# A change to a kernel

A Trainium2 kernel in raw Bass. Each change is traced through the code before it is run; then its result is given, and at the end why.

## The kernel

This version passes the check below. Parts that the changes do not touch are left out, as marked.

~~~python
from contextlib import ExitStack
import numpy as np
import concourse.bass as bass
from concourse import mybir
F32 = mybir.dt.float32
BF16 = mybir.dt.bfloat16
F16 = mybir.dt.float16
I32 = mybir.dt.int32
ALU = mybir.AluOpType
ACT = mybir.ActivationFunctionType
AXX = mybir.AxisListType.X
PE = mybir.EngineType.PE
DVE = mybir.EngineType.DVE
SP = mybir.EngineType.SP
P = 128
B = 64
G = 4
GS = 8
BK = 16
WIN = 8
BIG = 3.0e38
def bc(ap, shape):
    return ap.to_broadcast(shape)
class Link:
    def __init__(self, eng, sem):
        self.eng, self.sem, self.base, self.n = eng, sem, 0, 0
    def __call__(self, ins):
        self.n += 1
        ins.then_inc(self.sem, 1)
        self.eng.wait_ge(self.sem, self.base + self.n)
    def loop(self, start, it, per):
        self.base, self.n = it * per + start, 0
def upto(it, par, k=1):
    return it * (2 * k) + k * (par + 1)
def tiles(it, par):
    return bass.ds(it * (2 * G) + par * G, G)
class Env:
    pass
# ... lines 39 to 44 stand in the diff
def banks(nc, st, name, shape):
    size = int(np.prod(shape[1:]))
    full = -(-size // BANK) * BANK
    t = st.enter_context(nc.psum_tensor(name, [P, full], F32))
    v = t[0:shape[0], 0:size]
    if len(shape) == 3:
        v = v.rearrange("p (a b) -> p a b", a=shape[1])
    return v
def masks(nc, E, sb, s_mask):
    E.ones = sb("ones", [P, P], F32)
    E.ident = sb("ident", [P, P], F32)
    E.identb = sb("identb", [P, P], BF16)
    E.identh = sb("identh", [P, P], F16)
    E.notafter = sb("notafter", [P, P], F16)
    E.fold = sb("fold", [P, 2, B], F16)
    E.twoI = sb("twoI", [B, 2, B], F32)
    E.lane_i = sb("lane_i", [P, 2], I32)
    E.lane = sb("lane", [P, 1], F32)
    E.iotab = sb("iotab", [P, B], BF16)
    E.after = sb("after", [P, P], F32)
    E.iota_i = sb("iota_i", [P, E.NPX], I32)
    E.iota = sb("iota", [P, E.NPX], F32)
def masks_pool(nc, pool, E, s_ones, s_mask):
    nc.gpsimd.memset(E.ones[:, :], 1.0).then_inc(s_ones, 1)
    pool.wait_ge(s_ones, 1)
    for out, cmp, way in ((E.ident, ALU.is_equal, 1), (E.after, ALU.is_gt, -1)):
        nc.gpsimd.affine_select(out=out[:, :], in_=E.ones[:, :], pattern=[[-way, P]], compare_op=cmp, fill=0.0,
                                base=0, channel_multiplier=way)
    nc.gpsimd.iota(E.lane_i[:, 0:1], pattern=[[0, 1]], base=0, channel_multiplier=1)
    nc.gpsimd.iota(E.iota_i[:, :], pattern=[[1, E.NPX]], base=0, channel_multiplier=0).then_inc(s_mask, 1)
# ... lines 75 to 79 left out
        self.ohT = sb(n + "_ohT", [P, 2, GS, P], F16)
        self.tab = sb(n + "_tab", [P, 2, GS + 1, B], F16)
        self.M = sb(n + "_M", [P, GS, P], F16)
        self.tmp = sb(n + "_tmp", [P, GS, B], F32)
# ... lines 84 to 100 left out
def nth(it, par, k=1):
    return it * 2 + par + k
def group(it, par, ahead=0):
    return bass.ds(it * (2 * GS) + (par + ahead) * GS, GS)
def onehot(nc, E, out, part, tile0, n=B):
    return nc.vector.tensor_tensor(out, bc(E.iota[:, None, 0:n], [P, G, n]),
                                   bc(part[:, bass.ds(tile0, G)][:, :, None], [P, G, n]), ALU.is_equal)
def rank_line_in(nc, sp, R, lines, it, par):
    sp.wait_ge(R.ohT_ready, nth(it, par, 1))
    sp.dma_start(R.line[:, par], bc(lines[:, group(it, par, 2), :], [P, GS, P])).then_inc(R.line_in[par], 16)
def rank_first_lines(nc, sp, R, lines):
    for par in (0, 1):
        sp.dma_start(R.line[:, par], bc(lines[:, par * GS:(par + 1) * GS, :], [P, GS, P])).then_inc(R.line_in[par], 16)
def rank_onehots(nc, E, R, keys, tiles_, par):
    nc.vector.tensor_tensor(R.ohhi[:, par], bc(E.iotab[:, None, None, :], [P, GS, 2, B]),
                            bc(keys[:, 0, tiles_][:, :, None, None], [P, GS, 2, B]), ALU.is_equal)
    nc.vector.tensor_tensor(R.ohlo[:, par], bc(E.iotab[:, None, :], [P, GS, B]),
                            bc(keys[:, 1, tiles_][:, :, None], [P, GS, B]), ALU.is_equal).then_inc(R.oh_ready, 1)
def rank_onehots_turned(nc, dve, E, R, par, loaded):
    dve.wait_ge(R.line_in[par], loaded)
    nc.vector.tensor_scalar(R.ohT[:, par], R.line[:, par], E.lane[:, 0:1], None, ALU.is_equal).then_inc(R.ohT_ready, 1)
def rank_tensor_counts(nc, R, par):
    for i in range(GS):
        nc.tensor.matmul(R.psP[par][:, i:, :], R.ohhi[:, par, i].rearrange("p k c -> p (k c)"),
                         bc(R.ohlo[:, par, i, None, :], [P, GS - i, B]), start=(i == 0), stop=False)
def rank_tensor_base(nc, E, R, par):
    nc.tensor.matmul(R.psP[par][:, :, :], E.fold[:, :, :].rearrange("p k c -> p (k c)"), bc(R.tab[:, 1 - par, GS, None, :], [P, GS, B]),
                     start=False, stop=True).then_inc(R.sums_ready, 1)
def rank_tensor_same(nc, E, R, par):
    for q in (0, GS // 2):
        nc.tensor.matmul(R.psE[:, q:q + GS // 2, :], E.identh[:, :], bc(E.notafter[:, None, :], [P, GS // 2, P]),
                         start=True, stop=False)
        for j in range(q, q + GS // 2):
            last = nc.tensor.matmul(R.psE[:, j, :], R.ohT[0:B, par, j, :], R.ohT[0:B, par, j, :], start=False,
                                    stop=(j == q + GS // 2 - 1))
    last.then_inc(R.same_ready, 1)
def rank_tensor_start(nc, pe, E, R, T0):
    nc.tensor.matmul(R.psP[1][:, GS - 1, :], E.twoI[:, :, :].rearrange("p k c -> p (k c)"), T0, start=True, stop=True).then_inc(R.sums_ready, 1)
    pe.wait_ge(R.oh_ready, 1)
    rank_tensor_counts(nc, R, 0)
    pe.wait_ge(R.tab_ready, 1)
# ... lines 142 to 148 stand in the diff
    rank_tensor_base(nc, E, R, 1 - par)
    pe.wait_ge(R.M_ready, nth(it, par, 1))
    pe.wait_ge(R.look_free, nth(it, par, 1))
    for j in range(GS):
        nc.tensor.matmul(R.psL[:, j, :], R.ohT[:, par, j, :], R.tab[:, par, j, :], start=(j == 0), stop=False)
# ... lines 154 to 159 stand in the diff
    act.wait_ge(R.sums_ready, 1)
    nc.scalar.activation(R.tab[:, 1, GS], R.psP[1][:, GS - 1, :], ACT.Copy).then_inc(R.high_ready, 1)
def rank_scalar_high(nc, act, R, par, sums):
    act.wait_ge(R.sums_ready, sums)
    nc.scalar.activation(R.tab[:, par, 1:], R.psP[par][:, :, :], ACT.Copy)
    nc.scalar.activation(R.tab[:, par, 0], R.tab[:, 1 - par, GS], ACT.Copy).then_inc(R.high_ready, 1)
# ... lines 166 to 172 left out
def rank_vector_start(nc, dve, E, R, keys):
    dve.sem_inc(R.look_free, 1)
    for par in (0, 1):
# ... lines 176 to 182 left out
def rank_rows(nc, dve, E, R, keys, link, it, par, NT, scattered, padoff=None):
    rank_rest(nc, dve, R, 1 - par, nth(it, par, 2 + 1))
    dve.wait_ge(R.look_ready, nth(it, par, 1))
    nc.vector.tensor_tensor(R.tmp[:, :, :], R.psL[:, :, :], R.ohlo[:, par], ALU.mult).then_inc(R.look_free, 1)
    dve.wait_ge(R.look_free, nth(it, par, 2))
    rank_onehots(nc, E, R, keys, group(it, par, 2), par)
    rank_onehots_turned(nc, dve, E, R, par, 16 * it + 32)
    link(nc.vector.tensor_reduce(R.posf[:, :], R.tmp[:, :, :], AXX, ALU.add))
    if padoff is not None:
        link(nc.vector.tensor_tensor(R.posi[:, 0], R.posf[:, :], padoff[:, group(it, par)], ALU.add))
    else:
        link(nc.vector.tensor_copy(R.posi[:, 0], R.posf[:, :]))
    link(nc.vector.tensor_scalar(R.posi[:, 1], R.posi[:, 0], 127, None, ALU.bitwise_and))
    link(nc.vector.tensor_scalar(R.posi[:, 2], R.posi[:, 0], 7, None, ALU.arith_shift_right))
    dve.wait_ge(scattered[par], 128 * it + 64)
    nc.vector.scalar_tensor_tensor(R.row[:, par], R.posi[:, 1], float(NT), R.posi[:, 2],
                                   ALU.mult, ALU.add).then_inc(R.row_ready, 1)
def lines_tensor(nc, E, part, ps):
    Q = part.shape[1] // 4
    for c in range(4):
        ins = nc.tensor.matmul(ps[0:Q, c * P:(c + 1) * P], part[:, c * Q:(c + 1) * Q], E.ident[:, :], start=True, stop=True)
# ... lines 204 to 206 left out
def onehot_twice(nc, E, out, part):
    return nc.vector.tensor_tensor(out, bc(E.iota[:, None, None, 0:B], [P, G, 2, B]),
                                   bc(part[:, :, None, None], [P, G, 2, B]), ALU.is_equal)
def look_up(nc, out, ohT, A, C, b):
    nc.tensor.matmul(out, ohT, A[:, bass.ds(b, 1), :], start=True, stop=False)
    return nc.tensor.matmul(out, ohT[0:B], C[:, bass.ds(b, 1), :], start=False, stop=True)
# ... lines 213 to 218 left out
def histogram_vector(nc, dve, E, H, hi, lo):
    def group(it, par):
        dve.wait_ge(H.counted, upto(it, par))
        for k, part in enumerate((hi, lo)):
            last = nc.vector.tensor_tensor(H.oh[:, par, k], bc(E.iota[:, None, 0:B], [P, G, B]),
                                           bc(part[:, tiles(it, par)][:, :, None], [P, G, B]), ALU.is_equal)
        last.then_inc(H.oh_ready, 1)
    with dve.Fori(0, H.n // (2 * G)) as it:
        for par in (0, 1):
# ... lines 228 to 231 left out
        for par in (0, 1):
# ... lines 233 to 240 left out
        self.oh = sb(n + "_hoh", [P, 2, 2, G, B], BF16)
        self.zero = sb(n + "_hzero", [P, B], BF16)
# ... lines 243 to 255 left out
def base_vector(nc, dve, E, H, link, T0, blk):
# ... lines 257 to 285 left out
        self.psT = ps("P_psT", [1, 2 * BANK], F32)
# ... lines 287 to 290 left out
def pairs_vector(nc, dve, E, H, Q, link):
    start = E.T0D[:, :].rearrange("p (q n) -> p q n", n=BK)
    count = H.c[:, 0].rearrange("p (q n) -> p q n", n=BK)
    first, last, n, end, sh, step = (Q.f[:, k] for k in (1, 2, 3, 4, 5, 6))
# ... lines 295 to 309 left out
    for q in range(4):
        ins = nc.vector.tensor_scalar(Q.M[:, q], E.iota[0:B, :], end[:, q:q + 1], None, ALU.is_ge)
# ... lines 312 to 315 left out
    psB, psT = (v.rearrange("p (a c) -> p a c", a=2)[:, :, 0:half] for v in (Q.psB, Q.psT))
    iota = E.iota[0:1, :].rearrange("p (a c) -> p a c", a=2)
# ... lines 318 to 329 left out
def pairs_tensor(nc, pe, E, H, Q):
# ... lines 331 to 335 left out
    for k in (0, 1):
        cut = slice(k * BANK, k * BANK + half)
        for q in range(4):
            M = Q.M[:, q, k * half:(k + 1) * half]
            nc.tensor.matmul(Q.psB[:, cut], E.ones[0:B, 0:1], M, start=(q == 0), stop=(q == 3))
        for q in range(4):
            M = Q.M[:, q, k * half:(k + 1) * half]
            ins = nc.tensor.matmul(Q.psT[:, cut], Q.f[:, 6, q:q + 1], M, start=(q == 0), stop=(q == 3))
    ins.then_inc(Q.list_ready, 1)
NC = 7
def load_nodes(sp, dst, x, N, sem):
    full = N // B
# ... lines 348 to 363 left out
def phase_nodes0(nc, E, a, sem):
    N, NB = E.N, E.NB
    CW = NC * B
    with ExitStack() as st:
        def tmp(name, shape, dt):
            return st.enter_context(nc.sbuf_tensor(name, shape, dt))
        def pst(name, shape, dt):
            return banks(nc, st, name, shape)
        TW = 2 * B + B + 4
# ... lines 373 to 380 left out
        rest = tmp("n0_rest", [P, NC, TW], F32)
        bd = tmp("n0_bd", [B, 4, B], F32)
        M = tmp("n0_M", [B, 68], F32)
# ... lines 384 to 386 left out
        psT = pst("n0_psT", [B, CW], F32)
        psKV = pst("n0_psKV", [P, 8, 2 * B], F32)
        psQ = pst("n0_psQ", [P, NC, 68], F32)
        s_in, s_x, s_zero, s_link, s_var, s_sd, s_w, s_wc, s_M, s_q = (
            sem("n0_" + n) for n in ("in", "x", "zero", "link", "var", "sd", "w", "wc", "M", "q"))
        s_h, s_hs, s_T, s_Tc, s_tab, s_t1, s_rest, s_t2, s_third = (
            sem("n0_" + n) for n in ("h", "hs", "T", "Tc", "tab", "t1", "rest", "t2", "third"))
        s_taken = sem("n0_taken")
        H, D = 4, 16
# ... lines 396 to 426 left out
                def transposed():
                    nc.vector.tensor_copy(hT2[:, :, :, :], bc(psT[:, :].rearrange("p (j c) -> p j c", c=B)[:, :, None, :],
                                                              [B, NC, 2, B])).then_inc(s_Tc, 1)
# ... lines 430 to 497 left out
def phase_sort_src(nc, E, sem):
    NT, EF = E.NT, E.EF
    with ExitStack() as st:
        def tmp(name, shape, dt):
            return st.enter_context(nc.sbuf_tensor(name, shape, dt))
        def pst(name, shape, dt):
            return banks(nc, st, name, shape)
        sd = tmp("sd", [P, NT, E.RD], F32)
        KL = tmp("KL", [P, 2, NT + 2 * GS], F32)
        hiS = tmp("hiS", [P, NT + 2 * GS], F32)
        keyS, loS = KL[:, 0], KL[:, 1]
        pad = tmp("pad", [P, NT], F32)
        keys = tmp("keysS", [P, 2, NT + 2 * GS], BF16)
        n = NT // (2 * GS)
        Q = (NT + 2 * GS) // 4
        with ExitStack() as st2:
# ... lines 514 to 517 left out
            s_sd, s_link, s_hi, s_flat, s_copied, s_lines = (
# ... lines 519 to 555 left out
        R = Rank(nc, tmp, pst, sem, "RS")
        lineD = tmp("lineD", [P, 2, GS, P], BF16)
        ohDT = tmp("ohDT", [P, 2, GS, P], BF16)
        pay = tmp("payS", [P, 2, GS, E.RS], F32)
        psKV = pst("psKV", [P, GS, 2 * B], F32)
        s_ohDT, s_kv, s_pay, s_key, s_link, s_taken, s_taken2 = (
            sem("es_" + k) for k in ("ohDT", "kv", "pay", "key", "link", "taken", "taken2"))
        s_lineD = [sem("es_lineD0"), sem("es_lineD1")]
        with nc.Block() as block:
            @block.sync
            def _(sp):
                def lines(tiles_, par):
                    sp.dma_start(lineD[:, par], bc(E.line_dst[:, tiles_, :], [P, GS, P])).then_inc(s_lineD[par], 16)
                rank_first_lines(nc, sp, R, E.line_src)
                for par in (0, 1):
                    lines(slice(par * GS, (par + 1) * GS), par)
                with sp.Fori(0, n) as it:
                    for par in (0, 1):
                        rank_line_in(nc, sp, R, E.line_src, it, par)
                        sp.wait_ge(s_ohDT, nth(it, par, 1))
                        lines(group(it, par, 2), par)
                for par in (0, 1):
                    sp.wait_ge(R.line_in[par], 16 * n + 16)
                    sp.wait_ge(s_lineD[par], 16 * n + 16)
            @block.tensor
            def _(pe):
                rank_tensor_start(nc, pe, E, R, E.T0S[:, :])
# ... lines 583 to 599 stand in the diff
                rank_scalar_high(nc, act, R, 0, 2)
# ... lines 601 to 610 stand in the diff
                link = Link(dve, s_link)
                dve.sem_inc(s_pay, 1)
                def turned(par, loaded):
                    dve.wait_ge(s_lineD[par], loaded)
                    nc.vector.tensor_scalar(ohDT[:, par], lineD[:, par], E.lane[:, 0:1], None, ALU.is_equal).then_inc(s_ohDT, 1)
                rank_vector_start(nc, dve, E, R, keys)
                turned(0, 16)
                turned(1, 16)
# ... lines 619 to 625 stand in the diff
                            last = nc.vector.tensor_tensor(
                                pay[:, par, :, k * B:(k + 1) * B].rearrange("p t (h j) -> p t h j", h=4),
                                psKV[:, :, k * B:(k + 1) * B].rearrange("p t (h j) -> p t h j", h=4),
# ... lines 629 to 635 stand in the diff
                limit = pool.to_reg(P * NT - 1)
                with pool.Fori(0, n) as it:
                    for par in (0, 1):
                        pool.wait_ge(R.row_ready, nth(it, par, 1))
                        pool.wait_ge(s_key, nth(it, par, 1))
                        pool.wait_ge(s_pay, nth(it, par, 2))
                        pool.sem_inc(s_taken2, 1)
                        for j in range(GS):
                            nc.gpsimd.indirect_dma_start(
                                out=E.ss_rows, out_offset=bass.IndirectOffsetOnAxis(ap=R.row[:, par, j:j + 1], axis=0),
                                in_=pay[:, par, j, :], in_offset=None,
                                bounds_check=limit, oob_is_err=False).then_inc(E.scatS[par], 16)
                for par in (0, 1):
                    pool.wait_ge(E.scatS[par], 128 * n + 64)
U = 4
FAR = 1.0e30
def phase_logits0(nc, E, sem):
    NT, RS, H = E.NT, E.RS, 4
    with ExitStack() as st:
        def tmp(name, shape, dt):
# ... lines 656 to 751 stand in the diff
    with ExitStack() as st:
        def tmp(name, shape, dt=F32):
            return st.enter_context(nc.sbuf_tensor(n + name, shape, dt))
        def pst(name, shape):
            return banks(nc, st, n + name, shape)
        X = tmp("X", [Q, 4, H, P])
# ... lines 758 to 773 left out
        s_X, s_Xc, s_link, s_ends, s_E, s_carry, s_C, s_M, s_Mt, s_sub, s_exp = (
# ... lines 775 to 777 left out
        with nc.Block() as block:
# ... lines 779 to 813 left out
            def _(dve):
# ... lines 815 to 839 left out
                first, final = ends[:, 2], ends[:, 3]
# ... lines 841 to 858 left out
                link(nc.vector.tensor_scalar(Rup[:, :, :], Rup[:, :, :], FAR, -FAR, ALU.mult, ALU.add))
                link(nc.vector.tensor_scalar(Rdown[:, :, :], Rdown[:, :, :], FAR, -FAR, ALU.mult, ALU.add))
# ... lines 861 to 869 left out
                    v = lg[:, c * Q:(c + 1) * Q, 4 * k:4 * k + 4]
                    nc.vector.tensor_tensor(v, v, psMt[i % 2].rearrange("p (h q) -> p q h", h=4), ALU.subtract).then_inc(s_sub, 1)
            @block.scalar
            def _(act):
                act.wait_ge(s_sub, 4 * HX)
# ... lines 875 to 958 stand in the diff
    return v.rearrange("(c p) -> p c", p=p)
def phase_nodes1(nc, E, a, sem):
    N, NB = E.N, E.NB
    CW = NC * B
    H = 4
    H1 = 8
    with ExitStack() as st:
        def tmp(name, shape, dt=F32):
            return st.enter_context(nc.sbuf_tensor("n1_" + name, shape, dt))
        def pst(name, shape):
            return banks(nc, st, "n1_" + name, shape)
# ... lines 970 to 975 left out
        rows = tmp("rows", [1, 2, B])
# ... lines 977 to 992 left out
        psT = pst("psT", [B, CW])
        psA = pst("psA", [B, 2 * H1])
# ... lines 995 to 1003 left out
        with nc.Block() as block:
# ... lines 1005 to 1025 left out
            def _(pool):
                nc.gpsimd.memset(sel[:, :], 0.0).then_inc(s_zero, 1)
                pool.wait_ge(s_zero, 1)
                nc.gpsimd.affine_select(out=sel[:, :].rearrange("p (h j) -> p h j", h=H),
                                        in_=sel[:, :].rearrange("p (h j) -> p h j", h=H),
                                        pattern=[[-1, H], [0, B // H]], compare_op=ALU.not_equal, fill=1.0,
                                        base=-B, channel_multiplier=1).then_inc(s_zero, 1)
# ... lines 1033 to 1165 left out
def phase_gather1(nc, E, sem):
    NT, H, W = E.NT, 8, E.RH
    with ExitStack() as st:
        def tmp(name, shape, dt=F32):
            return st.enter_context(nc.sbuf_tensor("g1_" + name, shape, dt))
        g = tmp("g", [P, 2, G, W])
        idx = tmp("idx", [P, 2, G], I32)
        oh = tmp("oh", [P, 2, G, B])
        ohT = tmp("ohT", [B, 2, G, P])
        sum_ = tmp("sum", [P, G, H])
        psT = banks(nc, st, "g1_psT", [B, G, P])
# ... lines 1177 to 1179 left out
        s_oh, s_T, s_ohT, s_r, s_lg, s_link, s_free, s_taken, s_taken2 = (
# ... lines 1181 to 1183 left out
        with nc.Block() as block:
# ... lines 1185 to 1211 left out
            def _(pe):
                with pe.Fori(0, n) as it:
                    blocks = blocks_of(nc, PE, E.blkD, it, E.NB)
# ... lines 1215 to 1240 left out
                def onehots(tile0, par):
                    sl = bass.ds(tile0, G)
                    nc.vector.tensor_copy(idx[:, par], E.srcI[:, sl])
                    nc.vector.tensor_tensor(oh[:, par], bc(E.iota[:, None, 0:B], [P, G, B]),
                                            bc(E.loD[:, sl][:, :, None], [P, G, B]), ALU.is_equal).then_inc(s_oh, 1)
# ... lines 1246 to 1262 left out
    _, v = nc.values_load_multi_w_load_instructions(
        v, engines=[engine], min_val=0, max_val=most,
        skip_runtime_bounds_check_because="pairs_vector cuts them off at the last tile and bucket")
    return v
def phase_sum1(nc, E, sem):
    NT, H, W, V = E.NT, 8, E.RH, B + 1
# ... lines 1269 to 1271 left out
        def tmp(name, shape, dt=F32):
            return st.enter_context(nc.sbuf_tensor("a1_" + name, shape, dt))
        rows = E.rows1
        val = tmp("val", [P, UW, WIN, P])
        nodes_i = tmp("nodes_i", [P, BK * (E.NK + 1)], I32)
        nodes = tmp("nodes", [P, BK * (E.NK + 1)])
        zero = tmp("zero", [1, 4 * P], BF16)
        psA = [banks(nc, st, f"a1_ps{u}", [P, WIN, P]) for u in range(UW)]
        s_in = [sem(f"a1_in{u}") for u in range(UW)]
        s_val, s_sum, s_acc, s_zero, s_nodes, s_link = (
            sem("a1_" + k) for k in ("val", "sum", "acc", "zero", "nodes", "link"))
# ... lines 1283 to 1317 left out
                def values(window, u):
                    ts = pair_values(nc, DVE, E.pair_t[0:1, bass.ds(window, 1)].rearrange("p w j -> p (w j)"), NT - 1)
                    bs = pair_values(nc, DVE, E.pair_b[0:1, bass.ds(window, 1)].rearrange("p w j -> p (w j)"), E.NK)
                    dve.wait_ge(s_sum, window + 1)
                    for j in range(WIN):
                        t, b = ts[j], bs[j]
                        last = nc.vector.scalar_tensor_tensor(
                            val[:, u, j].rearrange("p (n h) -> p n h", h=H),
                            bc(nodes[:, bass.ds(b * BK, BK)][:, :, None], [P, BK, H]),
                            E.keyD[:, bass.ds(t, 1)],
                            bc(E.lg1[:, bass.ds(t, 1), :], [P, BK, H]), ALU.is_equal, ALU.mult)
                    last.then_inc(s_val, 1)
# ... lines 1330 to 1346 left out
    N, NB = E.N, E.NB
# ... lines 1348 to 1351 left out
        def tmp(name, shape, dt=F32):
            return st.enter_context(nc.sbuf_tensor("d_" + name, shape, dt))
        def pst(name, shape):
            return banks(nc, st, "d_" + name, shape)
# ... lines 1356 to 1451 left out
                def transposed(c):
                    pe.wait_ge(s_rec, c + 1)
                    for g in range(4):
                        pe.wait_ge(s_rbc, c * 4 + g + 1)
                        for k in range(KG):
                            for s in (0, 1):
                                last = nc.tensor.matmul(ps[2 + g % 2][s * B:(s + 1) * B, k * B:(k + 1) * B],
                                                        E.acc1[:, c * KC + g * KG + k, 0:B], byhead[:, s],
                                                        start=True, stop=True)
                        last.then_inc(s_Rb, 1)
# ... lines 1462 to 1584 left out
    N, NT, NT0 = E.N, E.NT, E.NT0
    with ExitStack() as st:
        def tmp(name, shape, dt):
            return st.enter_context(nc.sbuf_tensor(name, shape, dt))
        def pst(name, shape, dt):
            return banks(nc, st, name, shape)
        H = Hist(nc, tmp, pst, sem, "D", NT0)
        HS = Hist(nc, tmp, pst, sem, "S", NT0)
        Q = Pairs(nc, E, tmp, pst, sem)
        hiS = tmp("hiS0", [P, NT0], F32)
        loS = tmp("loS0_", [P, NT0], F32)
# ... lines 1596 to 1598 left out
        s_ones, s_mask, s_fill, s_in, s_dve, s_low = (sem(n) for n in
                                                      ("s_ones", "s_mask", "s_fill", "s_in", "s_dve", "s_low"))
        s_hz, s_w, s_attr = sem("s_hz"), sem("s_w"), sem("s_attr")
        full = P - 1
        last = E.E - full * NT0
# ... lines 1604 to 1680 left out
        def tmp(name, shape):
            return st.enter_context(nc.sbuf_tensor("e_" + name, shape, F32))
        U = tmp("U", [P, NT0 // G * P])
        at = tmp("at", [P, 2, NG * G * EF])
        atT = tmp("atT", [G * EF, 2, CW])
        ssp = tmp("ssp", [P, 2, CW])
        psT = [banks(nc, st, f"e_psT{k}", [G * EF, CW]) for k in (0, 1)]
        psN = [banks(nc, st, f"e_psN{k}", [P, CW]) for k in (0, 1)]
        psW = [banks(nc, st, f"e_psW{k}", [P, CW]) for k in (0, 1)]
        s_at, s_T, s_Tc, s_N, s_Nc, s_abs, s_exp, s_ln, s_ssp, s_W, s_Wc, s_b, s_link, s_taken = (
            sem("e_" + k) for k in ("at", "T", "Tc", "N", "Nc", "abs", "exp", "ln", "ssp", "W", "Wc", "b", "link", "taken"))
# ... lines 1692 to 1694 left out
        cuts = (slice(0, half * CW), slice(half * CW, n * CW))
        def two(it, par, k=0):
# ... lines 1697 to 1704 left out
                def transposed(par):
                    pe.sem_inc(s_taken, 1)
                    for q in range(NG):
                        last = nc.tensor.matmul(psT[par][:, q * P:(q + 1) * P], at[:, par, q * G * EF:(q + 1) * G * EF],
                                                E.ident[:, :], start=True, stop=True)
                    last.then_inc(s_T, 1)
# ... lines 1711 to 1787 left out
def phase_sort_dst(nc, E, sem):
    NT, NT0 = E.NT, E.NT0
    W = 2 * E.EF
    with ExitStack() as st:
        def tmp(name, shape, dt):
            return st.enter_context(nc.sbuf_tensor(name, shape, dt))
        def pst(name, shape, dt):
            return banks(nc, st, name, shape)
        n = NT0 // (2 * GS)
        Q = (NT0 + 2 * GS) // 4
        keys = tmp("keysD", [P, 2, NT0 + 2 * GS], BF16)
# ... lines 1799 to 1817 left out
        R = Rank(nc, tmp, pst, sem, "RD")
        pay = tmp("payD", [P, 2, GS, E.RD], F32)
        s_link, s_pay, s_taken = sem("s_linkD"), sem("s_payD"), sem("s_takenD")
# ... lines 1821 to 1872 left out
def build(nc, a, out, dbg=None):
    E = Env()
    E.N, E.E, E.EF = a["x"].shape[0], a["src"].shape[0], a["edge_attr_16"].shape[1]
    E.NB = -(-E.N // B)
    per = 2 * G * P
    E.NT0 = -(-E.E // per) * 2 * G
    most = (E.NT0 * P + E.NB * (P - 1)) // P
    E.NT = -(-most // (4 * G)) * 4 * G
    E.RD = 2 + 2 * E.EF
    E.RS = 2 * B + 2
    E.RH = B + 1 + 8
    E.NK = E.NB * (B // BK)
    E.NW = -(-(E.NT0 + E.NK) // (3 * WIN)) * 3
    E.NPX = (E.NW + 1) * WIN
    sdt = nc.dram_tensor("by_dst", (P, E.NT * E.RD), F32, kind="Internal").ap()
    E.sd = sdt
    sst = nc.dram_tensor("by_src", (P, E.NT * E.RS), F32, kind="Internal").ap()
    E.ss = sst
    E.ss_rows = sst.rearrange("p (t f) -> (p t) f", f=E.RS)
    E.line_edge, E.line_src, E.line_dst = (
        nc.dram_tensor(name, (1, t + 2 * GS, P), BF16, kind="Internal").ap()
        for name, t in (("line_edge", E.NT0), ("line_src", E.NT), ("line_dst", E.NT)))
    E.table1 = nc.dram_tensor("table1", (E.NB * B, E.RH), F32, kind="Internal").ap()
    E.hg = nc.dram_tensor("by_dst_h", (P, E.NT * E.RH), F32, kind="Internal").ap()
    E.sd_rows = sdt.rearrange("p (t f) -> (p t) f", f=E.RD)
    with ExitStack() as top:
        def sb(name, shape, dt):
            return top.enter_context(nc.sbuf_tensor(name, shape, dt))
        taken = []
        def sem(name):
            taken.append(nc.alloc_semaphore(name))
            return taken[-1]
        masks(nc, E, sb, None)
        E.T0D = sb("T0D", [B, B], F32)
        E.blkD = sb("blkD", [1, E.NT], I32)
        E.T0S = sb("T0S", [B, B], F32)
        E.blkS = sb("blkS", [1, E.NT], I32)
        E.loD = sb("loD", [P, E.NT + 2 * GS], F32)
        E.keyD = sb("keyD", [P, E.NT], F32)
        E.pair_t0 = sb("pair_t0", [1, E.NW + 1], I32)
        E.pair_b0 = sb("pair_b0", [1, E.NW + 1], I32)
        E.pair_t = sb("pair_t", [1, E.NW + 1, WIN], I32)
        E.pair_b = sb("pair_b", [1, E.NW + 1, WIN], I32)
        E.pair_at = sb("pair_at", [1, E.NW + 1, 2, WIN], I32)
        E.srcI = sb("srcI", [P, E.NT + G], I32)
        E.x1 = sb("x1", [B, E.NB, B], F32)
        E.ertab = sb("ertab", [B, E.NB, 8], F32)
        E.scatD = [sem("scatD0"), sem("scatD1")]
        E.scatS = [sem("scatS0"), sem("scatS1")]
        def hand_over():
            nc.clear_and_free_semaphores(taken)
            taken.clear()
            nc.all_engine_barrier()
        def stack(st):
            return lambda name, shape, dt: st.enter_context(nc.sbuf_tensor(name, shape, dt))
# ... lines 1928 to 1943 left out
        with ExitStack() as first:
# ... lines 1945 to 1947 left out
            E.qA = sb1("qA", [P, E.NB, B + 4], BF16)
            E.qC = sb1("qC", [B, E.NB, B + 4], BF16)
            with ExitStack() as st:
                E.kvA = stack(st)("kvA", [P, E.NB, 2 * B], BF16)
                E.kvC = stack(st)("kvC", [B, E.NB, 2 * B], BF16)
                phase_nodes0(nc, E, a, sem)
                phase_sort_src(nc, E, sem)
            hand_over()
            E.acc0 = sb1("acc0", [B + 4, E.NB * B], F32)
            with ExitStack() as st:
                sb2 = stack(st)
                E.lg0 = sb2("lg0", [P, E.NT + 2 * G, 4], F32)
# ... lines 1960 to 1966 stand in the diff
        with ExitStack() as second:
            sb1 = stack(second)
            E.rows1 = sb1("rows1", [P, 3, WIN, E.RH], F32)
            E.acc1 = sb1("acc1", [P, E.NK + WIN, B + 1], F32)
            with ExitStack() as st:
                E.lg1 = stack(st)("lg1", [P, E.NT + G, 8], F32)
                phase_gather1(nc, E, sem)
                phase_softmax(nc, E, sem, "m1_", E.lg1, E.keyD, 8, E.acc1[:, :, :])
# ... lines 1975 to 1993 left out
~~~

## The check

Each version is built for the chip and then run in the instruction-level simulator with its race detector on. The run must end, and the outputs must be finite and agree with the reference within bounds. A version can fail by a data race, a semaphore race, a deadlock, NaN or inf, wrong values, a read of memory that it has not written, or a refusal by the build. The simulator fills memory that was never written with NaN and refuses most reads of bytes that still belong to an earlier tile.

## Change 1, to the kernel above

~~~diff
--- before.py
+++ after.py
@@ -39,6 +39,11 @@
 def blocks_of(nc, engine, blk, it, NB, groups=2):
     _, v = nc.values_load_multi_w_load_instructions(
         blk[0:1, bass.ds(it * (groups * G), groups * G)], engines=[engine], min_val=0, max_val=NB - 1,
+        skip_runtime_bounds_check_because="base_vector cuts them off at the last block")
+    return v
+def eight_blocks(nc, engine, blk, g, NB):
+    _, v = nc.values_load_multi_w_load_instructions(
+        blk[0:1, bass.ds(g * GS, GS)], engines=[engine], min_val=0, max_val=NB - 1,
         skip_runtime_bounds_check_because="base_vector cuts them off at the last block")
     return v
 BANK = 512
@@ -142,7 +147,7 @@
     rank_tensor_base(nc, E, R, 0)
     pe.wait_ge(R.ohT_ready, 1)
     rank_tensor_same(nc, E, R, 0)
-def rank_tensor_group(nc, pe, E, R, it, par):
+def rank_tensor_group(nc, pe, E, R, it, par, between=None):
     pe.wait_ge(R.oh_ready, nth(it, par, 2))
     rank_tensor_counts(nc, R, 1 - par)
     pe.wait_ge(R.tab_ready, nth(it, par, 2))
@@ -154,6 +159,8 @@
     for j in range(GS):
         last = nc.tensor.matmul(R.psL[:, j, :], R.M[:, j, :], R.ohlo[:, par, j, :], start=False, stop=(j == GS - 1))
     last.then_inc(R.look_ready, 1)
+    if between is not None:
+        between()
     pe.wait_ge(R.ohT_ready, nth(it, par, 2))
     rank_tensor_same(nc, E, R, 1 - par)
 def rank_scalar_start(nc, act, R):
@@ -583,17 +590,17 @@
                 with pe.Fori(0, n) as it:
                     blocks = blocks_of(nc, PE, E.blkD, it, E.NB, 4)
                     for par in (0, 1):
-                        pe.wait_ge(s_ohDT, nth(it, par, 1))
-                        pe.wait_ge(s_pay, nth(it, par, 1))
-                        pe.sem_inc(s_taken, 1)
-                        for j in range(GS):
-                            nc.tensor.matmul(psKV[:, j], ohDT[:, par, j], E.kvA[:, bass.ds(blocks[par * GS + j], 1), :],
-                                             start=(j % 4 == 0), stop=False)
-                        for j in range(GS):
-                            last = nc.tensor.matmul(psKV[:, j], ohDT[0:B, par, j],
-                                                    E.kvC[:, bass.ds(blocks[par * GS + j], 1), :], start=False, stop=(j % 4 == 3))
-                        last.then_inc(s_kv, 1)
-                        rank_tensor_group(nc, pe, E, R, it, par)
+                        def tables():
+                            pe.wait_ge(s_ohDT, nth(it, par, 1))
+                            pe.wait_ge(s_pay, nth(it, par, 1))
+                            for j in range(GS):
+                                nc.tensor.matmul(psKV[:, j], ohDT[:, par, j], E.kvA[:, bass.ds(blocks[par * GS + j], 1), :],
+                                                 start=(j % 4 == 0), stop=False)
+                            for j in range(GS):
+                                last = nc.tensor.matmul(psKV[:, j], ohDT[0:B, par, j],
+                                                        E.kvC[:, bass.ds(blocks[par * GS + j], 1), :], start=False, stop=(j % 4 == 3))
+                            last.then_inc(s_kv, 1)
+                        rank_tensor_group(nc, pe, E, R, it, par, tables)
             @block.scalar
             def _(act):
                 rank_scalar_start(nc, act, R)
@@ -601,10 +608,10 @@
                 rank_scalar_same(nc, act, R, 1)
                 with act.Fori(0, n) as it:
                     for par in (0, 1):
+                        rank_scalar_high(nc, act, R, 1 - par, nth(it, par, 3))
                         act.wait_ge(E.scatS[par], 128 * it + 64)
                         nc.scalar.activation(pay[:, par, :, 2 * B:], KL[:, :, group(it, par)].rearrange("p k t -> p t k"),
                                              ACT.Copy).then_inc(s_key, 1)
-                        rank_scalar_high(nc, act, R, 1 - par, nth(it, par, 3))
                         rank_scalar_same(nc, act, R, nth(it, par, 2))
             @block.vector
             def _(dve):
@@ -619,7 +626,7 @@
                 with dve.Fori(0, n) as it:
                     link.loop(0, it, 2 * RANK_LINKS)
                     for par in (0, 1):
-                        dve.wait_ge(E.scatS[par], 128 * it + 64)
+                        rank_rows(nc, dve, E, R, keys, link, it, par, NT, E.scatS, pad)
                         dve.wait_ge(s_kv, nth(it, par, 1))
                         for k in (0, 1):
                             w = sd[:, group(it, par), 2 + k * EF:2 + (k + 1) * EF]
@@ -629,7 +636,6 @@
                                 bc(w[:, :, None, :], [P, GS, 4, EF]), ALU.mult)
                         last.then_inc(s_pay, 1)
                         turned(par, 16 * it + 32)
-                        rank_rows(nc, dve, E, R, keys, link, it, par, NT, E.scatS, pad)
                     assert link.n == 2 * RANK_LINKS, link.n
             @block.gpsimd
             def _(pool):
@@ -656,96 +662,109 @@
             return st.enter_context(nc.sbuf_tensor(name, shape, dt))
         def pst(name, shape):
             return banks(nc, st, name, shape)
-        rows = tmp("l0_rows", [P, U, G, RS], F32)
-        oh = tmp("l0_oh", [P, 2, G, 2, B], BF16)
-        ohT = tmp("l0_ohT", [P, 2, G, P], BF16)
-        prod = tmp("l0_prod", [P, 2, G, B], F32)
-        dot = tmp("l0_dot", [P, 2, G, H], F32)
-        psT = pst("l0_psT", [P, G, P])
-        psQ = [pst(f"l0_psQ{k}", [P, G, B + H]) for k in (0, 1)]
+        rows = tmp("l0_rows", [P, U, GS, RS], F32)
+        oh = tmp("l0_oh", [P, 2, GS, 2, B], BF16)
+        ohT = tmp("l0_ohT", [P, 2, GS, P], BF16)
+        prod = tmp("l0_prod", [P, 2, GS, B], F32)
+        dot = tmp("l0_dot", [P, 2, GS, H], F32)
+        psT = pst("l0_psT", [P, GS, P])
+        psQ = [pst(f"l0_psQ{k}", [P, GS, P]) for k in (0, 1)]
         s_in = [sem(f"l0_in{u}") for u in range(U)]
-        s_used, s_keys, s_oh, s_T, s_ohT, s_q, s_link, s_taken = (
-            sem("l0_" + k) for k in ("used", "keys", "oh", "T", "ohT", "q", "link", "taken"))
-        n = NT // (U * G)
-        assert NT % (U * G) == 0
+        s_used, s_keys, s_oh, s_T, s_ohT, s_q, s_link = (
+            sem("l0_" + k) for k in ("used", "keys", "oh", "T", "ohT", "q", "link"))
+        n, rest = divmod(NT // GS, U)
         ss = E.ss.rearrange("p (t f) -> p t f", f=RS)
-        def group(it, u):
-            return bass.ds(it * (U * G) + u * G, G)
+        def at(it, u):
+            return bass.ds(it * (U * GS) + u * GS, GS)
         with nc.Block() as block:
             @block.sync
             def _(sp):
+                def load(it, u):
+                    sp.wait_ge(s_used, it * U + u + 1)
+                    sp.wait_ge(s_keys, it * U + u + 1)
+                    sp.dma_start(rows[:, u], ss[:, at(it, u), :]).then_inc(s_in[u], 16)
                 with sp.Fori(0, n) as it:
                     for u in range(U):
-                        sp.wait_ge(s_used, it * U + u + 1)
-                        sp.wait_ge(s_keys, it * U + u + 1)
-                        sp.dma_start(rows[:, u], ss[:, group(it, u), :]).then_inc(s_in[u], 16)
-                sp.wait_ge(s_used, U * (n - 1) + 1 + U)
-                sp.wait_ge(s_keys, U * (n - 1) + 1 + U)
-                sp.dma_start(rows[:, 0], ss[:, 0:G, :]).then_inc(s_in[0], 16)
-                sp.wait_ge(s_used, U * (n - 1) + 2 + U)
-                sp.wait_ge(s_keys, U * (n - 1) + 2 + U)
-                sp.dma_start(rows[:, 1], ss[:, G:2 * G, :]).then_inc(s_in[1], 16)
+                        load(it, u)
+                for u in range(rest):
+                    load(n, u)
                 for u in range(U):
-                    sp.wait_ge(s_in[u], 16 * n + 16 * (u < 2))
+                    sp.wait_ge(s_in[u], 16 * (n + (u < rest)))
             @block.tensor
             def _(pe):
-                def transposed(par):
-                    for j in range(G):
+                def turned(par):
+                    for j in range(GS):
                         last = twice(nc, psT[:, j], oh[:, par, j], E)
                     last.then_inc(s_T, 1)
+                def queries(it, u, blocks, final):
+                    par, g1 = u % 2, it * U + u + 1
+                    if not final:
+                        pe.wait_ge(s_oh, g1 + 1)
+                        pe.wait_ge(s_ohT, g1)
+                        turned(1 - par)
+                    pe.wait_ge(s_ohT, g1)
+                    pe.wait_ge(s_used, g1 + U - 2)
+                    for j in range(GS):
+                        nc.tensor.matmul(psQ[par][:, j, 0:B + H], ohT[:, par, j], E.qA[:, bass.ds(blocks[j], 1), :],
+                                         start=(j % 4 == 0), stop=False)
+                    for j in range(GS):
+                        last = nc.tensor.matmul(psQ[par][:, j, 0:B + H], ohT[0:B, par, j], E.qC[:, bass.ds(blocks[j], 1), :],
+                                                start=False, stop=(j % 4 == 3))
+                    last.then_inc(s_q, 1)
                 pe.sem_inc(s_q, 2)
                 pe.wait_ge(s_oh, 1)
-                transposed(0)
+                turned(0)
                 with pe.Fori(0, n) as it:
-                    blocks = blocks_of(nc, PE, E.blkS, it, E.NB, U)
                     for u in range(U):
-                        par, g1 = u % 2, it * U + u + 1
-                        pe.wait_ge(s_oh, g1 + 1)
-                        pe.wait_ge(s_ohT, g1)
-                        transposed(1 - par)
-                        pe.wait_ge(s_used, g1 + U - 2)
-                        pe.sem_inc(s_taken, 1)
-                        for j in range(G):
-                            b = blocks[u * G + j]
-                            last = look_up(nc, psQ[par][:, j], ohT[:, par, j], E.qA, E.qC, b)
-                        last.then_inc(s_q, 1)
+                        queries(it, u, eight_blocks(nc, PE, E.blkS, it * U + u, E.NB), False)
+                for u in range(rest):
+                    queries(n, u, eight_blocks(nc, PE, E.blkS, n * U + u, E.NB), u == rest - 1)
             @block.scalar
             def _(act):
+                def copies(it, u):
+                    par, g1 = u % 2, it * U + u + 1
+                    act.wait_ge(s_T, g1)
+                    act.wait_ge(s_q, g1)
+                    nc.scalar.activation(ohT[:, par], psT[:, :, :], ACT.Copy).then_inc(s_ohT, 1)
+                    act.wait_ge(s_in[u], 16 * it + 16)
+                    nc.scalar.activation(E.keyS[:, at(it, u)], rows[:, u, :, 2 * B], ACT.Copy)
+                    nc.scalar.activation(E.loS[:, at(it, u)], rows[:, u, :, 2 * B + 1], ACT.Copy).then_inc(s_keys, 1)
                 act.sem_inc(s_keys, U)
                 with act.Fori(0, n) as it:
                     for u in range(U):
-                        par, g1 = u % 2, it * U + u + 1
-                        act.wait_ge(s_T, g1)
-                        act.wait_ge(s_q, g1)
-                        nc.scalar.activation(ohT[:, par], psT[:, :, :], ACT.Copy).then_inc(s_ohT, 1)
-                        act.wait_ge(s_in[u], 16 * it + 16)
-                        nc.scalar.activation(E.keyS[:, group(it, u)], rows[:, u, :, 2 * B], ACT.Copy)
-                        nc.scalar.activation(E.loS[:, group(it, u)], rows[:, u, :, 2 * B + 1], ACT.Copy).then_inc(s_keys, 1)
+                        copies(it, u)
+                for u in range(rest):
+                    copies(n, u)
             @block.vector
             def _(dve):
                 link = Link(dve, s_link)
-                def onehots(u, par):
-                    onehot_twice(nc, E, oh[:, par], rows[:, u, :, 2 * B + 1]).then_inc(s_oh, 1)
+                def onehots(it, u):
+                    dve.wait_ge(s_in[u], 16 * it + 16)
+                    nc.vector.tensor_tensor(oh[:, u % 2], bc(E.iotab[:, None, None, :], [P, GS, 2, B]),
+                                            bc(rows[:, u, :, 2 * B + 1][:, :, None, None], [P, GS, 2, B]),
+                                            ALU.is_equal).then_inc(s_oh, 1)
+                def logits(it, u, ahead):
+                    par, g1 = u % 2, it * U + u + 1
+                    if ahead:
+                        dve.wait_ge(s_T, g1)
+                        onehots(it + (u + 2) // U, (u + 2) % U)
+                    dve.wait_ge(s_q, g1 + 2)
+                    link(nc.vector.tensor_tensor(prod[:, par], rows[:, u, :, 0:B], psQ[par][:, :, 0:B], ALU.mult))
+                    link(nc.vector.tensor_reduce(dot[:, par], prod[:, par].rearrange("p t (h j) -> p t h j", h=H),
+                                                 AXX, ALU.add))
+                    nc.vector.tensor_tensor(E.lg0[:, at(it, u), :], dot[:, par], psQ[par][:, :, B:B + H],
+                                            ALU.add).then_inc(s_used, 1)
                 dve.sem_inc(s_used, U)
-                nc.vector.memset(E.loS[:, NT:], -1.0)
-                link(nc.vector.memset(E.lg0[:, NT:], 0.0))
                 for u in (0, 1):
-                    dve.wait_ge(s_in[u], 16)
-                    onehots(u, u)
-                dve.wait_ge(s_T, 1)
+                    onehots(0, u)
                 with dve.Fori(0, n) as it:
-                    link.loop(1, it, 2 * U)
+                    link.loop(0, it, 2 * U)
                     for u in range(U):
-                        par, g1 = u % 2, it * U + u + 1
-                        dve.wait_ge(s_in[(u + 2) % U], 16 * it + 16 * (1 + (u + 2) // U))
-                        onehots((u + 2) % U, par)
-                        dve.wait_ge(s_q, g1 + 2)
-                        link(nc.vector.tensor_tensor(prod[:, par], rows[:, u, :, 0:B], psQ[par][:, :, 0:B], ALU.mult))
-                        link(nc.vector.tensor_reduce(dot[:, par], prod[:, par].rearrange("p t (h j) -> p t h j", h=H),
-                                                     AXX, ALU.add))
-                        nc.vector.tensor_tensor(E.lg0[:, group(it, u), :], dot[:, par], psQ[par][:, :, B:],
-                                                ALU.add).then_inc(s_used, 1)
+                        logits(it, u, True)
                     assert link.n == 2 * U, link.n
+                link.loop(0, n, 2 * U)
+                for u in range(rest):
+                    logits(n, u, False)
 def phase_softmax(nc, E, sem, n, lg, key, H, sums):
     NT = E.NT
     Q = NT // 4
@@ -875,84 +894,83 @@
                 nc.scalar.activation(lg[:, 0:NT, :], lg[:, 0:NT, :], ACT.Exp)
             @block.gpsimd
             def _(pool):
-                nc.gpsimd.memset(sums, 0.0)
+                if sums is not None:
+                    nc.gpsimd.memset(sums, 0.0)
 def phase_sum0(nc, E, sem):
-    NT, RS, H = E.NT, E.RS, 4
+    NT, RS, H, NB = E.NT, E.RS, 4, E.NB
     V = B + H
     with ExitStack() as st:
         def tmp(name, shape, dt):
             return st.enter_context(nc.sbuf_tensor(name, shape, dt))
-        rows = tmp("a0_rows", [P, U, G, RS], F32)
-        oh = tmp("a0_oh", [P, 2, G, B], F32)
-        val = tmp("a0_val", [P, 2, G, V], F32)
-        psA = [banks(nc, st, f"a0_ps{k}", [V, G, B]) for k in (0, 1)]
+        rows = tmp("a0_rows", [P, U, GS, RS], F32)
+        oh = tmp("a0_oh", [P, 2, GS, B], F32)
+        val = tmp("a0_val", [P, 2, GS, V], F32)
+        zero = tmp("a0_zero", [1, BANK], BF16)
+        full = -(-NB * B // BANK)
+        psA = banks(nc, st, "a0_ps", [V, full * BANK])
         s_in = [sem(f"a0_in{u}") for u in range(U)]
-        s_link, s_val, s_sum, s_acc = (sem("a0_" + k) for k in ("link", "val", "sum", "acc"))
-        n = NT // (U * G)
+        s_val, s_used, s_sum, s_zero, s_all = (sem("a0_" + k) for k in ("val", "used", "sum", "zero", "all"))
+        n, rest = divmod(NT // GS, U)
         ss = E.ss.rearrange("p (t f) -> p t f", f=RS)
         with nc.Block() as block:
             @block.sync
             def _(sp):
+                def load(it, u):
+                    sp.wait_ge(s_used, it * U + u + 1)
+                    sp.dma_start(rows[:, u], ss[:, bass.ds(it * (U * GS) + u * GS, GS), :]).then_inc(s_in[u], 16)
                 with sp.Fori(0, n) as it:
                     for u in range(U):
-                        sp.wait_ge(s_val, it * U + u + 1)
-                        sp.dma_start(rows[:, u], ss[:, bass.ds(it * (U * G) + u * G, G), :]).then_inc(s_in[u], 16)
-                sp.wait_ge(s_val, U * (n - 1) + 1 + U)
-                sp.dma_start(rows[:, 0], ss[:, 0:G, :]).then_inc(s_in[0], 16)
-                sp.wait_ge(s_val, U * (n - 1) + 2 + U)
-                sp.dma_start(rows[:, 1], ss[:, G:2 * G, :]).then_inc(s_in[1], 16)
+                        load(it, u)
+                for u in range(rest):
+                    load(n, u)
                 for u in range(U):
-                    sp.wait_ge(s_in[u], 16 * n + 16 * (u < 2))
+                    sp.wait_ge(s_in[u], 16 * (n + (u < rest)))
             @block.tensor
             def _(pe):
+                def sums(it, u):
+                    blocks = eight_blocks(nc, PE, E.blkS, it * U + u, NB)
+                    pe.wait_ge(s_val, it * U + u + 1)
+                    for j in range(GS):
+                        last = nc.tensor.matmul(psA[:, bass.ds(blocks[j] * B, B)], val[:, u % 2, j], oh[:, u % 2, j],
+                                                start=False, stop=False)
+                    last.then_inc(s_sum, 1)
+                pe.wait_ge(s_zero, 1)
+                for k in range(full):
+                    nc.tensor.matmul(psA[:, k * BANK:(k + 1) * BANK], zero[:, 0:V], zero[:, :], start=True, stop=False)
+                pe.sem_inc(s_sum, 2)
                 with pe.Fori(0, n) as it:
                     for u in range(U):
-                        par, g1 = u % 2, it * U + u + 1
-                        pe.wait_ge(s_val, g1 + U)
-                        pe.wait_ge(s_acc, g1)
-                        for j in range(G):
-                            last = nc.tensor.matmul(psA[par][:, j], val[:, par, j], oh[:, par, j], start=True, stop=True)
-                        last.then_inc(s_sum, 1)
+                        sums(it, u)
+                for u in range(rest):
+                    sums(n, u)
+                for k in range(full):
+                    last = nc.tensor.matmul(psA[:, k * BANK:k * BANK + 1], zero[:, 0:V], zero[:, 0:1], start=False, stop=True)
+                last.then_inc(s_all, 1)
             @block.vector
             def _(dve):
-                link = Link(dve, s_link)
-                dve.sem_inc(s_val, U)
-                dve.sem_inc(s_acc, 2)
-                def values(tile0, u, par, loaded):
-                    sl = bass.ds(tile0, G)
-                    onehot(nc, E, oh[:, par], E.loS, tile0)
-                    yield
-                    nc.vector.tensor_copy(val[:, par, :, B:], E.lg0[:, sl, :])
-                    yield
-                    dve.wait_ge(s_in[u], loaded)
-                    nc.vector.tensor_tensor(val[:, par, :, 0:B].rearrange("p t (h j) -> p t h j", h=H),
+                def values(it, u):
+                    sl = bass.ds(it * (U * GS) + u * GS, GS)
+                    dve.wait_ge(s_sum, it * U + u + 1)
+                    nc.vector.tensor_tensor(oh[:, u % 2], bc(E.iota[:, None, 0:B], [P, GS, B]),
+                                            bc(E.loS[:, sl][:, :, None], [P, GS, B]), ALU.is_equal)
+                    nc.vector.tensor_copy(val[:, u % 2, :, B:], E.lg0[:, sl, :])
+                    dve.wait_ge(s_in[u], 16 * it + 16)
+                    nc.vector.tensor_tensor(val[:, u % 2, :, 0:B].rearrange("p t (h j) -> p t h j", h=H),
                                             rows[:, u, :, B:2 * B].rearrange("p t (h j) -> p t h j", h=H),
-                                            bc(E.lg0[:, sl, :][:, :, :, None], [P, G, H, B // H]),
+                                            bc(E.lg0[:, sl, :][:, :, :, None], [P, GS, H, B // H]),
                                             ALU.mult).then_inc(s_val, 1)
-                    yield
-                for u in (0, 1):
-                    for _ in values(u * G, u, u, 16):
-                        pass
+                    dve.sem_inc(s_used, 1)
+                dve.sem_inc(s_used, U)
+                nc.vector.memset(zero[:, :], 0.0).then_inc(s_zero, 1)
                 with dve.Fori(0, n) as it:
-                    blocks = blocks_of(nc, DVE, E.blkS, it, E.NB, U)
-                    link.loop(0, it, U * (G - 1))
                     for u in range(U):
-                        par, g1 = u % 2, it * U + u + 1
-                        ahead = values(it * (U * G) + (u + 2) * G, (u + 2) % U, par, 16 * it + 16 * (1 + (u + 2) // U))
-                        dve.wait_ge(s_sum, g1)
-                        for j in range(G):
-                            b = blocks[u * G + j]
-                            a = E.acc0[:, bass.ds(b * B, B)]
-                            ins = nc.vector.tensor_tensor(a, a, psA[par][:, j], ALU.add)
-                            if j < G - 1:
-                                link.n += 1
-                                ins.then_inc(s_link, 1)
-                                next(ahead)
-                                dve.wait_ge(s_link, link.base + link.n)
-                            else:
-                                ins.then_inc(s_acc, 1)
-                        dve.wait_ge(s_acc, g1 + 2)
-                    assert link.n == U * (G - 1)
+                        values(it, u)
+                for u in range(rest):
+                    values(n, u)
+                dve.wait_ge(s_all, 1)
+                for k in range(full):
+                    cut = slice(k * BANK, min((k + 1) * BANK, NB * B))
+                    nc.vector.tensor_copy(E.acc0[:, cut], psA[:, cut])
 def row(v):
     return v.rearrange("(p c) -> p c", p=1)
 def col(v, p):
@@ -1960,7 +1978,7 @@
                 E.loS = sb2("loS0", [P, E.NT + 2 * G], F32)
                 E.keyS = sb2("keyS0", [P, E.NT + 2 * G], F32)
                 phase_logits0(nc, E, sem)
-                phase_softmax(nc, E, sem, "m0_", E.lg0, E.keyS, 4, E.acc0[:, :])
+                phase_softmax(nc, E, sem, "m0_", E.lg0, E.keyS, 4, None)
                 phase_sum0(nc, E, sem)
             phase_nodes1(nc, E, a, sem)
         hand_over()
~~~

### Trace

1. Hunks, in order.
- `eight_blocks` is new: it loads 8 block numbers from `blk[0:1, g*GS...]`.
- `rank_tensor_group` gains `between`, called after `look_ready` and before the `rank_tensor_same` of the next group.
- In `phase_sort_src`, PE table look-ups become `tables()`, run as `between`, and `s_taken` loses its increment. ACT runs `rank_scalar_high` before the key copy. DVE runs `rank_rows` first and loses its own `E.scatS` wait.
- `phase_logits0` uses groups of 8 tiles instead of 4, with `n, rest = divmod(NT // GS, U)`. PSUM is `psT` at 2 banks and `psQ` at 2x2. The tail memsets of `loS` and `lg0` go.
- `phase_softmax` skips the memset when `sums` is None.
- `phase_sum0` accumulates in PSUM `psA` (`full` banks) with zeroing matmuls. Semaphores are `s_val, s_used, s_sum, s_zero, s_all`.
- The caller passes None instead of `E.acc0`.

2. Sort: can the new order deadlock? Let g = 2it+par. PE g now looks up, raises `look_ready`, then waits `s_ohDT` >= g+1 and `s_pay` >= g+1. For g=0, the two starting `turned` calls give `s_ohDT`=2 and `dve.sem_inc(s_pay, 1)` gives 1. For g=1, `s_pay`=2 needs DVE group 0 to finish its pay, which needs `s_kv`>=1 from PE 0. DVE 0 runs `rank_rows`, needing `look_ready`>=1, raised before the tables. `rank_rest` needs ACT's high for `sums_ready` 3, which PE 0 raises in its base matmul, also earlier. ACT then waits for scatter g-2, which needs row, key and pay of g-2. Each edge goes to an earlier group or an earlier place in the same group. No cycle is visible; the body of `rank_rest` is left out.

3. Sort: is `pay` still protected from the earlier scatter? The removed DVE wait was `E.scatS[par], 128 * it + 64`. `rank_rows` receives `E.scatS` as `scattered` and executes the same wait before writing `R.row`, ahead of the pay multiply. `psKV` is rewritten only after `s_pay` >= g+1, which is the preceding group's read. `ohDT[par]` is rewritten by `turned` after `s_kv`. These stay ordered. `rank_scalar_high` moves earlier but keeps its own `sums_ready` wait, which covers PE's last read of the `tab` half it writes. No printed wait names `s_taken`.

4. Logits: are PSUM and flags sound? 2+2+2 = 6 banks of 8. Four slices of 128 fp32 fill one bank. `start=(j % 4 == 0)` clears that bank's bits once; the other three slices overwrite where bits are clear, and the second loop adds. `psQ` columns 0:68 lie inside a slice. This agrees with the Trainium skill's PSUM page on two groups sharing a bank.

5. Logits: counts. `s_used` and `s_keys` start at 4. Load g needs both >= g+1: g=0..3 go at once, and g=4 needs group 0 used and keyed. Queries g wait `s_oh` >= g+2, `s_ohT` >= g+1 and `s_used` >= g+3; g=2 needs 5, so group 0 has left `psQ[0]`. ACT g waits `s_q` >= g+1 with 2 preset: g=2 needs queries 0 done, so `ohT[0]` is free. DVE g waits `s_T` >= g+1 before overwriting `oh[par]` for g+2. A middle trip keeps these distances. These `s_used` increments ride on the last `tensor_tensor` that reads rows' partner products, after links, so they are completions.

6. Logits: the tail. NT is a multiple of 16, so NT//8 is even and rest is 0 or 2. With rest=2, trips u=2,3 of the last iteration look ahead to groups 4n and 4n+1, which `load(n, u)` brings. PE's `final` holds at 4n+1. `link.loop(0, n, 2 * U)` continues at 8n. With rest=0, DVE would wait in `onehots` for a load never issued. The drawn sizes are not printed, so NT is unknown; remainder code suggests rest=2. This stays an open but conditional concern.

7. Do the removed memsets leave unwritten reads? `lg0` and `loS` tails beyond NT were read by the old two-group look-ahead in `phase_sum0`. New `values` runs over groups 0..NT/8-1 only, so the tail has no printed reader. The `acc0` memset is replaced: `nc.vector.tensor_copy(E.acc0[:, cut], psA[:, cut])` covers 0..NB*B over all k. The printed softmax memset is guarded by `if sums is not None`.

8. Sum: is accumulation sound? After `s_zero`, each bank gets one start matmul of 512 zeros on 68 partitions, setting all bits in three quadrants. Later `start=False` matmuls add at `blocks[j] * B`, 64 columns wide, never crossing a 512 boundary. A zero matmul per bank ends the group and `s_all` releases the copies. Banks `full` must be at most 8, so NB at most 64; N is not printed.

9. Sum: `oh`/`val` slots. `pe.sem_inc(s_sum, 2)` presets 2. DVE g waits `s_sum` >= g+1; g=2 needs 3, hence matmuls of group 0 complete, since that increment rides on the last matmul. PE g waits `s_val` >= g+1, riding on the last multiply. Closed by `last.then_inc(s_sum, 1)`.

10. Sum: `rows` slots. SP waits `s_used` >= g+1, with `dve.sem_inc(s_used, U)` giving 4. Groups 0..3 load freely. Load 4 into `rows[:, 0]` needs `s_used` = 5, which is the increment of DVE group 0. Is that increment a completion? The lines are the multiply reading `rows[:, u, :, B:2 * B]` with `.then_inc(s_val, 1)`, then separately `dve.sem_inc(s_used, 1)`. The multiply's completion is on `s_val`, but DVE does not wait on `s_val` before the separate increment. The Trainium skill's PSUM page states that semaphore ops are sequencer instructions, and that the sequencer waits only for earlier instructions to be dispatched, so such an increment is not a completion signal.

11. Is there another path? The old SP waited on `s_val`, raised by the multiply itself. New SP waits on `s_used` alone; no `s_val` or `s_sum` wait stands in `load`. So load 4 can start writing `rows[:, 0]` while the group 0 multiply (8x64 fp32 elements per partition) still reads it. The same holds for each g from 4 to the end. Nothing orders the two accesses. In time a DMA needs over half a microsecond to its first byte, so values may well survive, but a detector that follows semaphores has no edge.

12. Weighing. The strongest fault is the unordered DVE read and DMA write of `rows` in `phase_sum0`, present in every trip that reuses a slot. The rest=0 hang and a `full` above 8 depend on unseen sizes. The forecast is a data race, with doubt over whether the detector treats the standalone increment as following the multiply.

Verdict before the run: it fails with a data race (chance of passing: 35 in 100).

### Result

The version failed with a data race.

~~~text
RaceCondition: Single-core race (core 0)
WRITE(a0_rows) without proper synchronization with prior op READ(a0_rows) which is DVE instruction #2300, but this WRITE is only synchronized with DVE instructions through #2297. The current op is SDMA packets on HWDGE queue of SP (qSPDynamicHW) engines 0,1,2,3,4,5,6,7,8,9,10,11,12,13,14,15 (#304 on engine 0).
Prior Instruction I-4029 : DVE TensorTensor wait:S[a0_in0]>=R[DVE_tmp_4026] out=[dt.float32@a0_val_set:[[1088, 128], [68, 8], [1, 64]]] in=[dt.float32@a0_rows_set+64:[[4160, 128], [130, 8], [1, 64]], dt.float32@lg0_set:R[DVE_tmp_4022][[1888, 128], [1, 32], [0, 16]]] op=AluOpType.mult  update:S[a0_val]++1
Current Instruction I-3454 :  SP DMACopy out=[dt.float32@a0_rows_set:[[4160, 128], [1, 1040]], R64[SP_bcreg0_lo:SP_bcreg0_hi]] in=[dt.float32@by_src_set:R[SP_tmp_3452][[60320, 128], [1, 1040]], R64[SP_bcreg0_lo:SP_bcreg0_hi]] queue=qSPDynamicHW mode=Copy oob_is_err=True cce_op=AluOpType.bypass single_packet=False ant_dge_precooked=True  update:S[a0_in0]+=16
~~~

## Trying a fix

Steps 10 and 11 found it: the READ of `a0_rows`, DVE #2300 (I-4029), signals only `s_val`. The SDMA WRITE I-3454 reached DVE only through #2297. SP needs the multiply's own increment, so `s_val` should gate `load` again; the separate `s_used` then has no purpose.

~~~diff
--- before.py
+++ after.py
@@ -910,5 +910,5 @@
         psA = banks(nc, st, "a0_ps", [V, full * BANK])
         s_in = [sem(f"a0_in{u}") for u in range(U)]
-        s_val, s_used, s_sum, s_zero, s_all = (sem("a0_" + k) for k in ("val", "used", "sum", "zero", "all"))
+        s_val, s_sum, s_zero, s_all = (sem("a0_" + k) for k in ("val", "sum", "zero", "all"))
         n, rest = divmod(NT // GS, U)
         ss = E.ss.rearrange("p (t f) -> p t f", f=RS)
@@ -917,5 +917,5 @@
             def _(sp):
                 def load(it, u):
-                    sp.wait_ge(s_used, it * U + u + 1)
+                    sp.wait_ge(s_val, it * U + u + 1)
                     sp.dma_start(rows[:, u], ss[:, bass.ds(it * (U * GS) + u * GS, GS), :]).then_inc(s_in[u], 16)
                 with sp.Fori(0, n) as it:
@@ -930,5 +930,5 @@
                 def sums(it, u):
                     blocks = eight_blocks(nc, PE, E.blkS, it * U + u, NB)
-                    pe.wait_ge(s_val, it * U + u + 1)
+                    pe.wait_ge(s_val, it * U + u + 1 + U)
                     for j in range(GS):
                         last = nc.tensor.matmul(psA[:, bass.ds(blocks[j] * B, B)], val[:, u % 2, j], oh[:, u % 2, j],
@@ -960,6 +960,5 @@
                                             bc(E.lg0[:, sl, :][:, :, :, None], [P, GS, H, B // H]),
                                             ALU.mult).then_inc(s_val, 1)
-                    dve.sem_inc(s_used, 1)
-                dve.sem_inc(s_used, U)
+                dve.sem_inc(s_val, U)
                 nc.vector.memset(zero[:, :], 0.0).then_inc(s_zero, 1)
                 with dve.Fori(0, n) as it:
~~~

With `s_val` preset to 4, load g waits for g+1, which requires the multiply of group g-4 to have completed; PE's wait rises by the same 4, so it still requires group g. The message's row of 60320 over 130 gives 464 tiles, 58 groups, hence two remainder groups, and the counts close. The remaining risk is a later fault hidden so far, in the long PSUM accumulation or its closing matmuls; it looks moderate. Chance of passing: 84 in 100.

The patched version passed the check.

The patched version passes, so the race is gone, and no later fault showed in the accumulation or its closing matmuls; it was not run on a chip. The patch cures the fault: `load` now waits on the multiply's completion, and PE's added `U` only offsets the preset. It gives up only the separate semaphore, keeping the groups of 8 and the PSUM sums. No other printed wait relies on such a release.

## Why change 1 failed

The deciding rule is the Trainium skill's PSUM page: semaphore ops are sequencer instructions and can fire while the engine instruction is in flight, so the increment belongs on the producing instruction.

The kernel before change 1 kept to it: its `sp.wait_ge(s_val, it * U + u + 1)`, raised by the multiply itself, protected `rows`.

By that page a chip is exposed too: the load may overwrite `rows` while, or before, the multiply reads it. How often values would change is not run.

The trace in hindsight. The forecast was right, and steps 10 and 11 decided it. Step 12's doubt, whether the detector takes the standalone increment as following the multiply, is settled: it does not. Step 6's rest=0 hang is settled as well: NT=464 gives n=14 and rest=2, so it is not met. Step 8's limit on `full` is kept, since the patched version has the same allocation and builds. Step 2 leaned on `rank_rest`, whose body is left out; the patched version keeps that order and ends.

To carry over. When a buffer's release moves from a compute instruction's own `then_inc` to a separate `sem_inc` after it, check whether the next writer waits on anything that the last reader raises at its completion, or whether the engine itself waits for that completion before its `sem_inc`.
